# A change to a kernel

A Trainium2 kernel in Tile for eight cores. Each change is traced through the code before it is run; then its result is given, and at the end why.

## The inputs

From the reference program:

~~~python
kernel_name = 'mk_sandwich_d1_jaxref_r8_72153a'
~~~

The reference program's inputs, by name, type and shape, before any split over the cores:

~~~text
L0_attn_x: bfloat16 [2, 2048, 128]
L0_attn_wq: bfloat16 [128, 1024]
L0_attn_wk_down: bfloat16 [128, 64]
L0_attn_wv_down: bfloat16 [128, 64]
L0_attn_wk_up: bfloat16 [32, 128]
L0_attn_wv_up: bfloat16 [32, 128]
L0_attn_wo: bfloat16 [1024, 128]
L0_ffn_w1_w: bfloat16 [512, 128]
L0_ffn_w1_s: bfloat16 [512]
L0_ffn_w2_w: bfloat16 [512, 128]
L0_ffn_w2_s: bfloat16 [512]
L0_ffn_h1_w: bfloat16 [512, 512]
L0_ffn_h1_s: bfloat16 [512]
L0_ffn_h2_w: bfloat16 [512, 512]
L0_ffn_h2_s: bfloat16 [512]
L0_ffn_w3_w: bfloat16 [128, 512]
L0_ffn_w3_s: bfloat16 [128]
~~~

## The kernel

This version passes the check below. Parts that the changes do not touch are left out, as marked.

~~~python
import numpy as np
import concourse.bass as bass
import concourse.tile as tile
from concourse import mybir
from concourse.libnrt import PhysicalAddress, get_dma_mask_from_physical, logical_to_physical_core_id
ACT = mybir.ActivationFunctionType
ALU = mybir.AluOpType
F32 = mybir.dt.float32
BF16 = mybir.dt.bfloat16
EPS = 1e-5
SCALE = 128.0 ** -0.5
MASKED = -1e30
DEN_MIN, DEN_MAX = 1e-20, 1e20
def _mask(src, dst):
    return 0xFFFF if src == dst else get_dma_mask_from_physical(src, dst)
def _phys(arm, r):
    return logical_to_physical_core_id(arm.logical - arm.logical % 8 + r, arm.node_id_4)
def root_of(arm):
    dst = _phys(arm, 0)
    return PhysicalAddress.from_phys(dst, node_id=arm.node_id_4), _mask(_phys(arm, arm.logical % 8), dst)
def total_inc(arm):
# ... lines 22 to 27 stand in the diff
    out = outs[0]
    x = ins["L0_attn_x"]
    import contextlib
    ENG = [mybir.EngineType.PE, mybir.EngineType.Activation, mybir.EngineType.DVE, mybir.EngineType.Pool, mybir.EngineType.SP]
    st = contextlib.ExitStack()
    with st:
        cp = st.enter_context(tc.sbuf_pool(name="const", bufs=1))
        wk = st.enter_context(tc.sbuf_pool(name="work", bufs=2))
        pp = st.enter_context(tc.sbuf_pool(name="probs", bufs=6))
        ps_stack = contextlib.ExitStack()
        ps_v = st.enter_context(tc.psum_pool(name="ps_v", bufs=1))
        ps_m = st.enter_context(tc.psum_pool(name="ps_m", bufs=3))
        ps_s = ps_stack.enter_context(tc.psum_pool(name="ps_s", bufs=2))
# ... lines 41 to 43 left out
            return ps_m.tile(shape, dt, name="misc", tag="misc")
# ... lines 45 to 58 left out
        wn, sc = {}, {}
        for n in ("w1", "w2", "h1", "h2"):
            sc[n] = const([128, 4], BF16, f"{n}s")
            nc.sync.dma_start(out=sc[n][:], in_=ins[f"L0_ffn_{n}_s"].rearrange("(p t) -> p t", t=4))
# ... lines 63 to 68 left out
        for n in ("w1", "w2", "h1", "h2"):
# ... lines 70 to 74 left out
        order = tc.manual_schedule(engines={mybir.EngineType.PE, mybir.EngineType.Activation,
                                            mybir.EngineType.DVE, mybir.EngineType.Pool})
        order.__enter__()
        heat_ps = ps_v.tile([128, 512], F32, name="pv")
        def heat(k, n=512):
            for _ in range(k):
                PE.matmul(heat_ps[:, 0:n].rearrange("p (a q) -> p a q", q=128), lhsT=ident[:],
                          rhs=ident[:, None, :].to_broadcast([128, n // 128, 128]), start=True, stop=True)
# ... lines 83 to 94 left out
        gat = const([128, 4, 8, 128], BF16, "gat")
        res = const([128, 4, 128], BF16, "res")
        den_ok = const([128, 4, 8], BF16, "den_ok")
        ones = const([128, 1], BF16, "ones")
        n_ok = const([1, 1], mybir.dt.int32, "n_ok")
        V.memset(ident[:], 1.0)
        V.memset(epst[:], EPS)
        S.activation(warm[:, 0:1], epst[:], ACT.Sqrt)
        G.affine_select(out=ident[:], in_=ident[:], compare_op=ALU.is_equal, fill=0.0,
# ... lines 104 to 106 left out
        G.memset(ones[:], 1.0)
# ... lines 108 to 110 left out
        cidx = V.snap(V.partition_id() % 4, min_val=0, max_val=3)
        def late_consts():
            G.memset(wqk[:].bitcast(F32), 0.0)
            for j in range(4):
                G.memset(VL[j][:, :, :, 32:33], 1.0)
            for cp_ in range(4):
                blk = mask4[32 * cp_:32 * cp_ + 32]
                G.affine_select(out=blk, in_=blk, compare_op=ALU.is_ge, fill=MASKED,
                                base=-cp_, pattern=[[1, 4], [0, 4], [4, 32]], channel_multiplier=-4)
        def late_memsets():
            for t in range(1, 4):
                G.memset(dg[1][t][:].bitcast(F32)[:, :, :, 0:16 * t], 0.0)
        def gat_memset(j):
            G.memset(gat[:, j].bitcast(F32), 0.0)
# ... lines 125 to 131 left out
        def wku_trans():
            t = misc([128, 512], BF16)
            PE.transpose(t[:, 0:32], wku[:], ident[0:32, 0:32])
            S.copy(wkuT[:], t[:, 0:32])
        wqk_ps = []
        def wqk_mm(g):
            if g == 0:
                wqk_ps.append(misc([128, 2, 4, 32], F32))
# ... lines 140 to 146 left out
        wT = {n: const([128, 4, 128], BF16, f"{n}T") for n in ("w1", "w2", "w3")}
        for n in ("h1", "h2"):
            wT[n] = const([128, 4, 4, 128], BF16, f"{n}T")
        dg3 = const([128, 128], BF16, "dg_w3")
        cen = const([128, 128], BF16, "cen_w3")
        w2sh = const([128, 4], BF16, "w2sh")
        def scale_w(n, ts=range(4)):
            if n == "w3":
                G.tensor_tensor(dg3[:], ident[:], s3[:].to_broadcast([128, 128]), op=ALU.mult)
# ... lines 156 to 163 stand in the diff
                                op=ALU.mult)
        st0 = [const([128, 4, 6], F32, f"stt{j}") for j in range(4)]
        mv0 = [const([128, 4, 2], F32, f"mv0{j}") for j in range(4)]
        r0 = [const([128, 4], F32, f"r0{j}") for j in range(4)]
        xns = [const([128, 4, 128], BF16, f"xn{j}") for j in range(4)]
        xqTs = [const([128, 128], BF16, f"xqT{j}") for j in range(4)]
        xnTs = [const([128, 4, 4, 32], BF16, f"xnT{j}") for j in range(4)]
        def bn(j, cs):
# ... lines 172 to 176 left out
        def sqrt_rstd(j):
            S.activation(r0[j][:], mv0[j][:, :, 1], ACT.Sqrt, bias=epst[:, 0:1])
        def norm(j):
            for c in range(4):
                V.tensor_scalar(xns[j][:, c, :], x_sb[j][:, c, :], mv0[j][:, c, 0:1], r0[j][:, c:c + 1],
                                op0=ALU.subtract, op1=ALU.mult)
# ... lines 183 to 195 left out
        def qproj(j, split=False):
            qp = misc([128, 4, 128], F32)
            qb = misc([128, 4, 128], F32) if split else qp
# ... lines 199 to 202 left out
        def put_qt(j, qp, qb):
            if qp is not qb:
                S.copy(QT[j][:, 2:4], qb[:, 2:4])
# ... lines 206 to 216 left out
        def pool_rstd(j):
            e = wk.tile([128, 4], F32, name="e_ln0")
            V.tensor_scalar(e[:], mv0[j][:, :, 1], EPS, None, op0=ALU.add)
            G.tensor_tensor(r0[j][:], e[:], nhalf[:], op=ALU.pow)
# ... lines 221 to 223 left out
        hA = [hA01[:, :, 0], hA01[:, :, 1]] + [const([128, 4, 128], BF16, f"hA{j}")[:] for j in (2, 3)]
        hG = {}
        tail_pool = []
        def big():
            return tail_pool[0].tile([128, 4, 128], F32, name="big")
        def shifted_layer(fb):
# ... lines 230 to 251 left out
            def rstd(var, nm):
                r = new([128, 1], F32, nm)
                S.activation(r[:], var, ACT.Sqrt, bias=epst[:, 0:1])
# ... lines 255 to 265 left out
            with tc.For_i(0, 4) as j:
# ... lines 267 to 284 left out
                V.tensor_scalar(hi[:], mx[:], -1.0, None, op0=ALU.mult)
# ... lines 286 to 294 left out
                pvt = ps_v.tile([128, 512], F32, name="pv")
                pv = pvt[:, 0:264].rearrange("p (h e) -> p h e", h=8)
                for k in range(4):
                    for t in range(4):
                        P = pp.tile([128, 2, 4, 128], BF16, name="P")
# ... lines 300 to 309 left out
                rc, on = new([128, 8], F32, "rcf"), new([128, 8, 32], BF16, "onf")
# ... lines 311 to 321 left out
                x2, xf = new([128, 128], F32, "x2f"), new([128, 128], BF16, "xff")
                V.scalar_tensor_tensor(x2[:], ap_[:], r[:, 0:1], Xj[:], op0=ALU.mult, op1=ALU.add)
                mv, r = moments(x2[:], "b")
                V.tensor_scalar(xf[:], x2[:], mv[:, 0:1], r[:, 0:1], op0=ALU.subtract, op1=ALU.mult)
# ... lines 326 to 329 left out
                pa, pb = big(), big()
                for t in range(4):
                    PE.matmul(pa[:, t], lhsT=wT["w1"][:, t], rhs=xT[:], start=True, stop=True)
                    PE.matmul(pb[:, t], lhsT=wT["w2"][:, t], rhs=xT[:], start=True, stop=True)
                th, h = new([128, 4, 128], F32, "thf"), new([128, 4, 128], BF16, "hf")
                S.activation(th[:], pa[:], ACT.Tanh, scale=0.5)
                V.scalar_tensor_tensor(th[:], th[:], 1.0, pa[:], op0=ALU.add, op1=ALU.mult)
                V.tensor_tensor(h[:], th[:], pb[:], op=ALU.mult)
                for n in ("h1", "h2"):
                    ph = misc([128, 4, 128], F32)
                    mm4(ph, wT[n], h)
                    S.activation(h[:], ph[:], ACT.Gelu)
                pf = misc([128, 128], F32)
                for ti in range(4):
                    PE.matmul(pf[:], lhsT=h[:, ti], rhs=wT["w3"][:, ti], start=(ti == 0), stop=(ti == 3))
                r = moments(pf[:], "c")[1]
                V.scalar_tensor_tensor(res[:, bass.ds(j, 1)].rearrange("p o d -> p (o d)"), pf[:], r[:, 0:1], x2[:],
                                       op0=ALU.mult, op1=ALU.add)
# ... lines 348 to 353 left out
        N = len(steps)
        sps, Ps, pvs, ons = {}, {}, {}, {}
        def emit_s(n):
            j, jk, t, diag, first, last = steps[n]
            q0 = 32 * t if diag else 0
            w = 4 * (128 - q0)
            sps[n] = ps_s.tile([128, 2, 512], F32, name="sps")
            if diag:
                for g in range(2):
                    PE.matmul(sps[n][:, g, 0:w].rearrange("k (r q) -> k r q", r=4)[:, :, 0:32], lhsT=ident[:],
                              rhs=mask[:], start=True, stop=False, skip_group_check=True)
            for g in range(2):
                PE.matmul(sps[n][:, g, 0:w], lhsT=KT[jk][64 * g:64 * g + 64, t * 128:(t + 1) * 128],
                          rhs=QT[j][64 * g:64 * g + 64, :, q0:128], start=not diag, stop=True,
                          skip_group_check=diag)
        def emit_exp(n):
            j, jk, t, diag, first, last = steps[n]
            q0 = 32 * t if diag else 0
            w = 4 * (128 - q0)
            P = dg[j % 2][t] if diag else pp.tile([128, 2, 4, 128], BF16, name="P")
            Ps[n] = P
            S.activation(P[:, :, :, q0:128], sps[n][:, :, 0:w].rearrange("k g (r q) -> k g r q", r=4),
                         ACT.Exp, scale=SCALE)
        def emit_pv(n):
            j, jk, t, diag, first, last = steps[n]
            if first:
                pvs[j] = ps_v.tile([128, 512], F32, name="pv")
            pvt = pvs[j]
            pv = pvt[:, 0:264].rearrange("p (h e) -> p h e", h=8)
            for h in range(8):
                g, r = h // 4, h % 4
                PE.matmul(pv[:, h, :], lhsT=Ps[n][:, g, r, :], rhs=VL[jk][:, t, g, :],
                          start=(first and h == 0), stop=last, skip_group_check=True)
        def emit_dummy(j, k):
            PE.matmul(pvs[j][:, 264:512].rearrange("p (a q) -> p a q", a=2)[:, 0:k], lhsT=ident[:],
                      rhs=ident[:, None, 0:124].to_broadcast([128, k, 124]), start=False, stop=True, skip_group_check=True)
        def emit_on(j):
            pv = pvs[j][:, 0:264].rearrange("p (h e) -> p h e", h=8)
            rc = wk.tile([128, 8], F32, name="rc")
            V.reciprocal(rc[:], pv[:, :, 32])
            on = const([128, 8, 32], BF16, f"on{j}")
            V.tensor_tensor(on[:], pv[:, :, 0:32], rc[:, :, None].to_broadcast([128, 8, 32]), op=ALU.mult)
            ons[j] = on
        def emit_ok(j):
            pv = pvs[j][:, 0:264].rearrange("p (h e) -> p h e", h=8)
            big_enough = wk.tile([128, 8], BF16, name="big_enough")
            V.tensor_scalar(big_enough[:], pv[:, :, 32], DEN_MIN, None, op0=ALU.is_ge)
            V.scalar_tensor_tensor(den_ok[:, j], pv[:, :, 32], DEN_MAX, big_enough[:], op0=ALU.is_le, op1=ALU.mult)
# ... lines 402 to 407 left out
        heat(6)
# ... lines 409 to 418 left out
        S.activation(r1[:], mv1[:, 1:2], ACT.Sqrt, bias=epst[:, 0:1])
        S.copy(wqT[:, 0:4, :], t0[:])
        S.activation(warm[:, 1:2], epst[:], ACT.Exp)
# ... lines 422 to 424 left out
        heat(1, 256)
        wqk_mm(0)
        tp = trans(0)
        V.tensor_scalar(xq1[:], own(1), mv1[:, 0:1], r1[:, 0:1], op0=ALU.subtract, op1=ALU.mult)
        V.tensor_copy(xqTs[0][:], tp[:, bass.ds(cidx, 1), :].rearrange("p o q -> p (o q)"))
        wqk_mm(1)
        heat(2)
        V.tensor_copy(xnTs[0][:], tp[:].rearrange("d c (t p) -> d t c p", t=4))
        qq = qproj(0, True)
        kp = kproj(0)
        heat(1)
        put_qt(0, *qq)
        S.copy(KT[0][:, 0:128], kp[:, 0:128])
        V.tensor_copy(KT[0][:, 128:512], kp[:, 128:512])
        t1o = misc([128, 128], BF16)
        PE.transpose(t1o[:], xq1[:], ident[:])
# ... lines 441 to 507 stand in the diff
                env[key] = f(*a)
            return go
        def ln0_ops(j, nm, src, after, prio, fin_dur, fin, give=None):
            v, r = const([128, 1], F32, f"v{nm}{j}"), const([128, 1], F32, f"r{nm}{j}")
            sq = const([128, 129], BF16, f"sq{nm}{j}")
            k = f"{nm}{j}"
            op("sq" + k, "A", 250, lambda: S.activation(sq[:], src(), ACT.Square, scale=128 ** -0.5, accum_out=v[:]), after, prio)
            op("pw" + k, "G", 505, lambda: G.tensor_tensor(r[:], v[:], nhalf[:, 0:1], op=ALU.pow), ["sq" + k], prio)
            env["r", k] = r
            return op("fin" + k, "D", fin_dur, lambda: fin(v, r), ["pw" + k], prio, give=give)
        def eps_col(key):
            env[key] = misc([128, 512], F32)
            V.memset(env[key][:, 128:129], (128 * EPS) ** 0.5)
        def ln_ops(j, nm, src, after, prio, fin_dur, fin, give=None):
# ... lines 522 to 524 left out
            op("bn" + k, "D", 202, lambda: V.bn_stats(s6[:], src()), after, prio)
            op("ag" + k, "D", 75, lambda: V.bn_aggr(mv[:], s6[:]), ["bn" + k], prio)
            op("ep" + k, "D", 70, lambda: V.tensor_scalar(e[:], mv[:, 1:2], EPS, None, op0=ALU.add), ["ag" + k], prio)
            op("pw" + k, "G", 505, lambda: G.tensor_tensor(r[:], e[:], nhalf[:, 0:1], op=ALU.pow), ["ep" + k], prio)
            return op("fin" + k, "D", fin_dur, lambda: fin(mv, r), ["pw" + k], prio, give=give)
        def chunk_ops(j, dq, dk, own=False):
            if True:
                for c in range(4):
                    op(f"bn{j}{c}", "D", 202, lambda c=c: bn(j, [c]), prio=dq - 5)
                op(f"ag{j}", "D", 300, lambda: aggr(j), [f"bn{j}{c}" for c in range(4)], dq - 4)
                op(f"e0{j}", "D", 71, lambda: V.tensor_scalar(r0[j][:], mv0[j][:, :, 1], EPS, None, op0=ALU.add),
                   [f"ag{j}"], dq - 4)
                op(f"pw{j}", "G", 983, lambda: G.tensor_tensor(r0[j][:], r0[j][:], nhalf[:], op=ALU.pow), [f"e0{j}"], dq - 4)
            for c in range(4):
                op(f"nm{j}{c}", "D", 223,
                   lambda c=c: V.tensor_scalar(xns[j][:, c, :], x_sb[j][:, c, :], mv0[j][:, c, 0:1], r0[j][:, c:c + 1],
                                               op0=ALU.subtract, op1=ALU.mult), [f"pw{j}"], dq - 3)
            op(f"tr{j}", "P", 270, keep(f"tr{j}", trans, j), [f"nm{j}{c}" for c in range(4)], dq - 2, take=["misc"])
            if not own:
                op(f"xq{j}", "D", 131, lambda: V.tensor_copy(
                    xqTs[j][:], env[f"tr{j}"][:, bass.ds(cidx, 1), :].rearrange("p o q -> p (o q)")), [f"tr{j}"], dq - 2)
                op(f"q{j}", "P", 264, keep(f"q{j}", lambda: qproj(j)[0]), [f"xq{j}"], dq - 1, take=["misc"])
                op(f"Q{j}", "D", 600, lambda: V.tensor_copy(QT[j][:], env[f"q{j}"][:]), [f"q{j}"], dq - 1, give=["misc"])
            op(f"xn{j}", "D", 331, lambda: V.tensor_copy(
                xnTs[j][:], env[f"tr{j}"][:].rearrange("d c (t p) -> d t c p", t=4)),
               [f"tr{j}"] + ([] if own else [f"xq{j}"]), dk - 3, give=["misc"])
            op(f"k{j}", "P", 264, keep(f"k{j}", kproj, j), [f"xn{j}"], dk - 1, take=["misc"])
            op(f"K{j}", "D", 600, lambda: V.tensor_copy(KT[j][:], env[f"k{j}"][:]), [f"k{j}"], dk - 1, give=["misc"])
            op(f"v{j}", "P", 140, keep(f"v{j}", vproj, j), [f"xn{j}"], dk, take=["misc"])
            op(f"V{j}", "D", 331, lambda: put_vl(j, env[f"v{j}"]), [f"v{j}"], dk, give=["misc"])
        op("q1", "P", 264, keep("q1", lambda: qproj(1)[0]), prio=.2, take=["misc"])
        op("Q1", "D", 600, lambda: V.tensor_copy(QT[1][:], env["q1"][:]), ["q1"], .2, give=["misc"])
        op("v0", "P", 140, keep("v0", vproj, 0), prio=.5, take=["misc"])
        op("V0", "D", 331, lambda: put_vl(0, env["v0"]), ["v0"], 1.5, give=["misc"])
# ... lines 559 to 561 left out
        def wvo_t():
            env["wvot"] = misc([128, 512], BF16)
            PE.transpose(env["wvot"][:, 0:32], wvu[:], ident[0:32, 0:32])
        def wvo_mm():
            t = env["wvom"] = misc([128, 2, 128], F32)
# ... lines 567 to 570 left out
        op("wvot", "P", 70, wvo_t, prio=8, take=["misc"], ready=10500)
        op("wvoT", "D", 85, lambda: V.tensor_copy(wvuT[:], env["wvot"][:, 0:32]), ["wvot"], 8, give=["misc"])
        op("wvom", "P", 270, wvo_mm, ["wvoT"], 9, take=["misc"], ready=12200)
        op("wvor", "D", 331, lambda: V.tensor_reduce(wvo_m[:], env["wvom"][:], axis=mybir.AxisListType.X, op=ALU.add),
           ["wvom"], 10)
        op("wvos", "D", 70, lambda: V.tensor_scalar(wvo_m[:], wvo_m[:], -1.0 / 128, None, op0=ALU.mult), ["wvor"], 10)
        for g in range(2):
            op(f"wvo{g}", "D", 258, lambda g=g: V.tensor_scalar(wvo[:, g, :], env["wvom"][:, g, :], wvo_m[:, g:g + 1], None,
# ... lines 579 to 587 stand in the diff
                t = env[n, ti] = misc([128, 4, 128], BF16)
                for to in range(4):
                    s = wn[n][:, to, :]
                    if ti is not None:
                        s = s.rearrange("o (p t) -> o t p", t=4)[:, ti, :]
# ... lines 593 to 599 stand in the diff
            late = 34 if n == "h1" else 37
            sc_ = scale_ops(n, prio, 995, ready)
            for ti in range(4):
                op(f"{n}t{ti}", "P", 270, tr_w(n, ti), sc_, late + ti, take=["misc"])
                op(f"{n}{ti}", "D", 331, lambda n=n, ti=ti: V.tensor_copy(wT[n][:, ti], env[n, ti][:]), [f"{n}t{ti}"],
                   late + ti, give=["misc"])
        H = {n: [f"{n}{ti}" for ti in range(4)] for n in ("h1", "h2")}
        def w3_mm():
            t = env["w3t"] = misc([128, 4, 128], F32)
# ... lines 609 to 612 left out
        op("sc3", "G", 850, lambda: scale_w("w3"), prio=22, ready=16500)
        op("w3t", "P", 530, w3_mm, ["sc3"], 40, take=["misc"])
        op("w3", "D", 600, lambda: V.tensor_copy(wT["w3"][:], env["w3t"][:]), ["w3t"], 40, give=["misc"])
        for j in range(4):
            op(f"gat{j}", "G", 455, lambda j=j: gat_memset(j), prio=26 + j)
        def post_ops(j, p):
# ... lines 619 to 633 left out
            op(f"tpo{j}", "P", 135, tpo, [f"on{j}"], p(0), take=["misc"])
            op(f"onT{j}", "D", 200, lambda: V.tensor_copy(onT[:], env["tpo", j][:]), [f"tpo{j}"], p(1), give=["misc"])
            if j == 3:
                op("z", "D", 65, lambda: eps_col(("ap", 3)), ["on3"], p(2), take=["misc"])
            op(f"ap{j}", "P", 135, ap, [f"onT{j}", "wvo1"] + (["z"] if j == 3 else []), p(2), take=None if j == 3 else ["misc"])
            if j < 3:
                ln_ops(j, "l1", lambda: env["ap", j][:], [f"ap{j}"], p(3), 263, lambda mv, r: V.scalar_tensor_tensor(
                    x2s[j][:], env["ap", j][:], r[:, 0:1], x_sb[j][:, bass.ds(cidx, 1), :].rearrange("p o d -> p (o d)"),
                    op0=ALU.mult, op1=ALU.add), give=["misc"])
                ln_ops(j, "l2", lambda: x2s[j][:], [f"finl1{j}"], p(5), 256, lambda mv, r: V.tensor_scalar(
                    xf[:], x2s[j][:], mv[:, 0:1], r[:, 0:1], op0=ALU.subtract, op1=ALU.mult))
            else:
                mvx, xc, vxe = const([128, 2], F32, "mvx"), const([128, 128], F32, "xc"), const([128, 1], F32, "vxe")
                x2c, cj = const([128, 128], F32, "x2c"), const([128, 128], BF16, "cj")
                c2, va, vb, r2 = [const([128, 1], F32, n) for n in ("c2", "va", "vb", "r2")]
                op("mvx", "D", 70, lambda: V.tensor_copy(
                    mvx[:], mv0[j][:, bass.ds(cidx, 1), :].rearrange("p o s -> p (o s)")), [f"ag{j}"], 38)
                op("xc", "D", 256, lambda: V.tensor_scalar(xc[:], own(j), mvx[:, 0:1], None, op0=ALU.subtract), ["mvx"], 38)
                op("vxe", "D", 70, lambda: V.tensor_scalar(vxe[:], mvx[:, 1:2], 1.0 + EPS, None, op0=ALU.add), ["mvx"], 38)
# ... lines 653 to 663 stand in the diff
                   ["vab", "finl13"], p(3))
                op("x2", "D", 256, lambda: V.tensor_scalar(x2s[j][:], x2c[:], mvx[:, 0:1], None, op0=ALU.add),
                   ["finl13"], p(3) + 3)
            op(f"trx{j}", "P", 68, trx, [f"finl2{j}"], p(7), take=["misc"])
            op(f"xfT{j}", "D", 131, lambda: V.tensor_copy(xfT[j][:], env["trx", j][:]), [f"trx{j}"], p(8), give=["misc"])
        def up_mm(n, j, dst):
            for t in range(4):
                PE.matmul(dst[:, t, :], lhsT=wT[n][:, t, :], rhs=xfT[j][:], start=True, stop=True)
        def ffn_ops(j, p):
# ... lines 673 to 675 left out
                    env[n, "up", j] = misc([128, 4, 128], F32)
                    up_mm(n, j, env[n, "up", j])
                return go
            op(f"pa{j}", "P", 270, mm("w1"), [f"xfT{j}", "w1"], p(9), take=["misc"])
            op(f"pb{j}", "P", 270, mm("w2"), [f"xfT{j}", "w2", f"pa{j}"], p(11), take=["misc"])
            op(f"th{j}", "A", 480, lambda: S.activation(th[:], env["w1", "up", j][:], ACT.Tanh, scale=0.5), [f"pa{j}"], p(10))
            op(f"u{j}", "D", 602, lambda: V.scalar_tensor_tensor(u[:], th[:], 1.0, env["w1", "up", j][:], op0=ALU.add,
# ... lines 683 to 689 stand in the diff
            j, jk, t, diag, first, last = steps[n]
            w = 128 - 32 * t if diag else 128
            need = [f"Q{j}"] + ([f"K{jk}"] if jk else [])
            need = [a for a in need if a != "Q0"]
# ... lines 694 to 712 stand in the diff
        ffn_ops(1, lambda i: 15 + 1.2 * i)
        post_ops(2, lambda i: 26 + i)
        ffn_ops(2, lambda i: 26 + i)
        post_ops(3, lambda i: 38.5)
        op("table", "A", 1400, lambda: S.activation(warm[:, 0:1], epst[:], ACT.Gelu), [f"exp{N - 1}", "th0", "th1", "th2"], 41)
        def safe_mm():
            env["safe"] = misc([128, 512], F32)
            PE.matmul(env["safe"][0:1, 0:32], lhsT=ones[:], rhs=den_ok[:].rearrange("p j h -> p (j h)"), start=True, stop=True)
        n_okf = const([1, 1], F32, "n_okf")
        op("sf0", "P", 130, safe_mm, [f"ok{j}" for j in range(4)], 39.5, take=["misc"])
        op("sf1", "D", 98, lambda: V.tensor_reduce(n_okf[:], env["safe"][0:1, 0:32], axis=mybir.AxisListType.X, op=ALU.add),
           ["sf0"], 39.5, give=["misc"])
        op("sf2", "D", 69, lambda: V.tensor_copy(n_ok[:], n_okf[:]), ["sf1"], 39.5)
        gp = {n: const([128, 4, 2, 128], BF16, f"pair{n}") for n in ("h1", "h2")}
        go_ = {n: const([128, 4, 128], BF16, f"one{n}") for n in ("h1", "h2")}
        for n in ("h1", "h2"):
            hG[n, 0], hG[n, 1], hG[n, 2] = gp[n][:, :, 0], gp[n][:, :, 1], go_[n][:]
        def hid_ops(n, nm, w, src, after, prio, kind):
            def piece(to, tis):
                def go():
                    if 0 in tis and (to == 0 or w == 2 and to == 2):
                        env[nm] = (big()[:].rearrange("p (t s) q -> p t s q", t=2) if kind == "big" else
                                   misc([128, 4, 128], F32)[:] if kind == "misc" else
                                   ps_v.tile([128, 512], F32, name="pv")[:].rearrange("p (t q) -> p t q", t=4))
                        env[nm, to // 2] = env[nm]
                    for ti in tis:
                        PE.matmul(env[nm][:, to % 2 if w == 2 else to], lhsT=wT[n][:, ti, to, :], rhs=src[:, ti],
                                  start=(ti == 0), stop=(ti == 3))
                return go
            last = None
            for to in range(4):
                for tis in ([[0], [1], [2], [3]] if w == 2 else [[0, 1], [2, 3]]):
                    new = last is None or w == 2 and to == 2 and tis[0] == 0
                    last = op(f"{nm}{to}{tis[0]}", "P", 132, piece(to, tis), after + H[n] if last is None else [last], prio,
                              take=[kind] if new else None)
                if w == 2 and to % 2:
                    op(f"{nm}g{to}", "A", 480, lambda to=to: S.activation(gp[n][:, to - 1:to + 1], env[nm, to // 2], ACT.Gelu),
                       [last, "table"], prio, give=[kind])
            if w == 1:
                op(f"{nm}g3", "A", 480, lambda: S.activation(go_[n][:], env[nm], ACT.Gelu), [last, "table"], prio, give=[kind])
# ... lines 753 to 759 stand in the diff
                for ti in range(4):
                    PE.matmul(pf, lhsT=hG["h2", j][:, ti], rhs=wT["w3"][:, ti], start=(ti == 0), stop=(ti == 3))
            op(f"z{j}", "D", 65, lambda: eps_col(("pf", j)), after[:1], prio + 1, take=["misc"])
# ... lines 763 to 770 stand in the diff
                env[n, 3, i] = big() if kind == "big" else misc([128, 4, 128], F32)
                for t in range(2):
                    PE.matmul(env[n, 3, i][:, t, :], lhsT=wT[n][:, 2 * i + t, :], rhs=xfT[3][:], start=True, stop=True)
            return go
        for i in range(2):
            op(f"pa3{i}", "P", 132, up3("w1", i, "misc"), ["xfT3"], 38.5 + i / 100, take=["misc"])
        for i in range(2):
            op(f"pb3{i}", "P", 132, up3("w2", i, "big"), ["pa31"], 38.6 + i / 100, take=["big"])
        for i in range(2):
            hs = slice(2 * i, 2 * i + 2)
            op(f"th3{i}", "A", 264, lambda i=i: S.activation(th3[i][:], env["w1", 3, i][:, 0:2], ACT.Tanh, scale=0.5),
               [f"pa3{i}", "table"], 38.5 + i / 10)
            op(f"u3{i}", "D", 335, lambda i=i: V.scalar_tensor_tensor(u3[i][:], th3[i][:], 1.0, env["w1", 3, i][:, 0:2],
                                                                      op0=ALU.add, op1=ALU.mult),
               [f"th3{i}"], 38.5 + i / 10, give=["misc"])
# ... lines 786 to 804 stand in the diff
            def mm(a, tis, tos):
                def go():
                    if a == 0:
                        env[k, 0], env[k, 1] = big(), big()
                    for to, ti in [(to, ti) for to in tos for ti in tis] if a else [(to, ti) for ti in tis for to in tos]:
                        PE.matmul(env[k, to // 2][:, to % 2], lhsT=wT[n][:, ti, to, :], rhs=src[:, ti],
                                  start=(ti == 0 and to % 2 == 0), stop=(ti == 3), skip_group_check=True)
                return go
            op(k + "0", "P", 528, mm(0, [0, 1], range(4)), after[:1], 50, take=["big", "big"])
            op(k + "1", "P", 264, mm(1, [2, 3], [0, 1]), [k + "0"] + after, 50)
            op(k + "2", "P", 264, mm(2, [2, 3], [2, 3]), [k + "1"], 50)
            for i in range(2):
# ... lines 817 to 829 stand in the diff
                shifted_layer(fb)
            send(range(4))
        order.__exit__(None, None, None)
        for arm in tc.SwitchCoreId([mybir.EngineType.Pool]):
# ... lines 834 to 841 stand in the diff
~~~

## The check

Each version is built for the chip and then run in the instruction-level simulator with its race detector on. The run must end, and the outputs must be finite and agree with the reference within bounds. A version can fail by a data race, a semaphore race, a deadlock, NaN or inf, wrong values, a read of memory that it has not written, or a refusal by the build. The simulator fills memory that was never written with NaN and refuses most reads of bytes that still belong to an earlier tile. Tile gives a tile its slot at its first write; tiles of one tag take their slots in the order in which the code first writes them, while other ready work may be reordered; a deadlock over slots is found when the kernel is built. The race detector takes semaphore waits and drains, with what follows from them, as order. Queue order serves between TensorE's matmuls and transposes, except in the row-tile case below; on another engine it does not order a compute instruction's write after an earlier compute instruction's read, whatever the distance. It also counts as data races, when nothing orders them, two engines on one PSUM bank and 32-partition quadrant, reads included; two matmuls from different row tiles of one tiling mode into one bank and quadrant; and two Pool instructions in which different Q7 cores both read or both write the same 16 partitions, the cores being counted from each operand's start partition. A wait on an engine's compute instruction covers its earlier compute instructions. Most reads of SBUF or PSUM bytes last written under another tensor's name are refused, padding included.

## Change 1, to the kernel above

~~~diff
--- before.py
+++ after.py
@@ -22,6 +22,27 @@
     return sum(_mask(_phys(arm, r), _phys(arm, 0)).bit_count() for r in range(8))
 def input_shard_spec():
     return {"L0_attn_x": ("core_a", None, None)}
+ORDER = """
+gat2 gat0 w2sh gat3 gat1 exp0 bn13 bn11 q1 bn10 v0 bn12 exp1 Q1 +1 +1 S2 ag1 exp2 +2 +1 +1 S3 e01 bn23 pw1 bn20 exp3 +1
+S4 bn22 V0 wvot exp4 S5 wvoT bn21 pv0 nm12 pv1 nm10 pv2 exp5 nm11 pv3 nm13 S6 ag2 e02 wvom scw13 exp6 on0 tr1 scw20 S7
+xn1 pw2 tpo0 ok0 exp7 k1 onT0 pv4 bn33 pv5 scw21 K1 pv6 sch12 v1 pv7 nm22 S8 V1 nm23 S9 scw23 nm20 exp8 nm21 sch20 bn32
++2 +1 +1 tr2 wvor exp9 xq2 +1 +1 S10 wvos xn2 sch23 q2 exp10 wvo0 k2 wvo1 pv8 pv9 Q2 sc3 ap0 pv10 bnl10 S11 K2 scw10 S12
+exp11 scw22 v2 exp12 agl10 epl10 pv11 pwl10 on1 S13 w2t exp13 sch10 ok1 S14 finl10 pv12 bnl20 exp14 scw11 S15 V2 sch21
+pv13 bn31 tpo1 bn30 +1 exp15 S16 agl20 onT1 epl20 ag3 pwl20 ap1 mvx pv14 exp16 e03 S17 xc pw3 finl20 pv15 bnl11 trx0
+exp17 vxe agl11 S18 xfT0 epl11 scw12 nm33 pv16 nm31 pwl11 w1t exp18 nm30 nm32 pv17 sch13 w1 S19 finl11 S20 exp19 bnl21
+tr3 sch22 agl21 pa0 epl21 xq3 pv18 exp20 xn3 S21 pwl21 w2 exp21 v3 pv19 sch11 q3 finl21 pv20 Q3 S22 th0 S23 u0 exp22
+pv21 exp23 trx1 S24 xfT1 pv22 V3 pa1 exp24 S25 pv23 k3 exp25 on2 S26 h2t3 ok2 exp26 S27 h23 pv24 K3 pb0 exp27 pv25 pv26
+hA0 tpo2 S28 th1 onT2 S29 exp28 u1 ap2 h1t0 pv27 bnl12 exp29 h1t1 agl12 epl12 pv28 h11 S30 pwl12 h10 S31 exp30 finl12
+pv29 bnl22 pb1 exp31 pv30 agl22 epl22 hA1 S32 pwl22 +1 +1 S33 exp32 finl22 trx2 S34 exp33 xfT2 pa2 pb2 exp34 S35 th2 S36
+exp35 h2t2 h22 pv31 pv32 pv33 exp36 u2 pv34 S37 h1t3 hA2 exp37 S38 h13 h2t0 +1 exp38 S39 h20 h1t2 pv35 exp39 pv36 h12
+pv37 pv38 oneA00 oneA02 oneA10 table pv39 oneA12 oneA20 on3 oneA22 oneA30 oneA32 pairA00 pairA01 z tpo3 ok3 pairA02
+pairA03 oneAg3 onT3 pairA10 pairA11 pairA12 ap3 sf0 pairA13 sql13 pairA20 sf1 pairA21 pairAg1 pwl13 pairA22 sf2 cov
+pairA23 pairA30 pairA31 pairA32 va pairA33 vb h2t1 pairAg3 finl13 w3t vab h21 finl23 pairB00 pairB01 x2 pairB02 trx3
+pairB03 xfT3 pairB10 pairB11 w3 pairB12 pa30 pairB13 pa31 th30 pb30 pb31 th31 pairB20 u30 pairB21 pairBg1 pairB22
+pairB23 u31 pairB30 pairB31 hA30 pairB32 pairB33 hA31 pairBg3 | oneB00 oneB02 oneB10 z1 oneB12 z0 oneB20 out1 out0 sql31
+lasth10 sql30 pwl31 lasth11 pwl30 lasth12 finl31 lasth1g0 oneB22 oneB30 lasth1g1 oneB32 finl30 lasth20 oneBg3 send01
+lasth21 lasth22 z2 lasth2g0 out2 lasth2g1 z3 sql32 out3 pwl32 sql33 finl32 pwl33 finl33
+"""
 def kernel(tc, ins, outs):
     nc = tc.nc
     V, S, G, PE = nc.vector, nc.scalar, nc.gpsimd, nc.tensor
@@ -156,8 +177,6 @@
                 G.memset(cen[:], -1.0 / 128)
                 G.tensor_tensor(cen[:], cen[:], s3[:].to_broadcast([128, 128]), op=ALU.mult)
                 return
-            if n == "w2" and 0 in ts:
-                G.tensor_scalar(w2sh[:], sc[n][:], 0.5, None, op0=ALU.mult)
             sv = w2sh if n == "w2" else sc[n]
             for t in ts:
                 G.tensor_tensor(wn[n][:, t, :], wn[n][:, t, :], sv[:, t:t + 1].to_broadcast([128, wn[n].shape[2]]),
@@ -441,67 +460,24 @@
         emit_s(0)
         V.tensor_copy(xqTs[1][:], t1o[:])
         emit_s(1)
-        LAT = {"PA": 200, "PD": 200, "AP": 175, "AD": 155, "DP": 165, "DA": 160, "DG": 155, "GD": 70, "GP": 120,
-               "AG": 70, "DD": 127, "AA": 130, "GG": 100, "PP": 0}
-        free = {"P": 8450, "A": 8020, "D": 8220, "G": 5000}
-        bufs = {"misc": [8350, 7300, 8250], "sps": [], "pv": [0], "big": []}
-        waiting, done, uid = [], {}, [0]
-        def op(name, eng, dur, fn, after=(), prio=0, take=None, give=None, ready=0, lat=None):
-            uid[0] += 1
-            waiting.append(dict(name=name, eng=eng, dur=dur, fn=fn, after=after, prio=prio, take=take, give=give,
-                                ready=ready, id=uid[0]))
+        ops, phase, live = {}, [0], [None]
+        def op(name, eng, dur, fn, after=(), prio=0, take=None, give=None, ready=0, live=None):
+            ops[name] = dict(name=name, eng=eng, dur=dur, fn=fn, after=list(after), prio=prio, take=take or [],
+                             give=give or [], ready=ready, live=live, phase=phase[0])
             return name
-        def start_of(o):
-            t = max(free[o["eng"]], o["ready"])
-            if o["eng"] == "P" and (o["name"][0] == "S") != rows[0]:
-                t = max(t, drained[0])
-            for a in o["after"]:
-                e, end = done.get(a.strip("~"), (None, 0))
-                if e is None:
-                    return None
-                t = max(t, end + (0 if a[0] == "~" else LAT.get(e + o["eng"], 150)))
-            for k in set(o["take"] or ()):
-                need = o["take"].count(k)
-                if len(bufs[k]) < need:
-                    return None
-                t = max(t, sorted(bufs[k])[need - 1])
-            return t
-        live, rows, drained = [None], [False], [0]
-        def schedule(until=None):
-            while waiting and (until is None or until not in done):
-                cand = {}
-                for o in waiting:
-                    t = start_of(o)
-                    if t is not None:
-                        cand.setdefault(o["eng"], []).append((t, o["prio"], o["id"], o))
-                assert cand, [(o["name"], o["after"], o["take"]) for o in waiting]
-                eng = min(cand, key=lambda e: min(c[0] for c in cand[e]))
-                tol = {"P": 90, "A": 60, "D": 60, "G": 250}[eng]
-                for t, p, _, o in sorted(cand[eng], key=lambda c: c[:3]):
-                    if not any(p2 < p and t + o["dur"] > max(t2, t) + tol for t2, p2, _, o2 in cand[eng]):
-                        break
-                if eng == "P" and t - free["P"] > 170 and live[0] != "none":
-                    k = 2 if t - free["P"] > 280 else 1
+        emitted = set()
+        def emit(tokens):
+            for tok in tokens:
+                if tok[0] == "+":
                     if live[0] is None:
-                        heat(1, 128 * k)
+                        heat(1, 128 * int(tok[1:]))
                     else:
-                        emit_dummy(live[0], k)
-                    free["P"] += 55 * k
+                        emit_dummy(live[0], int(tok[1:]))
                     continue
-                waiting.remove(o)
+                o = ops[tok]
+                assert all(a.strip("~") in emitted or a.strip("~") in ("S0", "S1") for a in o["after"]), tok
+                emitted.add(tok)
                 o["fn"]()
-                end = t + o["dur"]
-                free[eng] = end
-                if eng == "P":
-                    rows[0], drained[0] = o["name"][0] == "S", end + 109
-                done[o["name"]] = (eng, end)
-                for k in (o["take"] or ()):
-                    bufs[k].remove(min(bufs[k]))
-                for g in (o["give"] or ()):
-                    bufs[g].append(end + 170)
-                trace(o, t)
-        def trace(o, t):
-            pass
         env = {}
         def keep(key, f, *a):
             def go():
@@ -579,9 +555,11 @@
                                                                op0=ALU.add), ["wvos"] + (["wvo0"] if g else []), 10,
                give=["misc"] if g else None)
         def scale_ops(n, prio, dur, ready):
-            names = []
+            names, first = [], []
+            if n == "w2":
+                first = [op("w2sh", "G", 182, lambda: G.tensor_scalar(w2sh[:], sc[n][:], 0.5, None, op0=ALU.mult), prio=prio)]
             for t in range(4):
-                names.append(op(f"sc{n}{t}", "G", dur, lambda t=t: scale_w(n, [t]), prio=prio, ready=ready))
+                names.append(op(f"sc{n}{t}", "G", dur, lambda t=t: scale_w(n, [t]), first, prio, ready=ready))
             return names
         def tr_w(n, ti=None):
             def go():
@@ -593,7 +571,7 @@
                     PE.transpose(t[:, to, :], s, ident[:])
             return go
         for n, prio, ready in (("w1", 8, 12600), ("w2", 11, 13000)):
-            sc_ = scale_ops(n, prio, 355 + (46 if n == "w2" else 0), ready)
+            sc_ = scale_ops(n, prio, 355, ready)
             op(n + "t", "P", 270, tr_w(n), sc_, prio + 8, take=["misc"])
             op(n, "D", 331, lambda n=n: V.tensor_copy(wT[n][:], env[n, None][:]), [n + "t"], prio + 8, give=["misc"])
         for n, prio, ready in (("h1", 14, 14500), ("h2", 20, 16100)):
@@ -653,11 +631,11 @@
                 ln0_ops(j, "l1", lambda: env["ap", j][:, 0:129], [f"ap{j}", "table"], p(3), 263, lambda v, r: V.scalar_tensor_tensor(
                     x2c[:], env["ap", j][:, 0:128], r[:, 0:1], xc[:], op0=ALU.mult, op1=ALU.add), give=["misc"])
                 op("cov", "D", 263, lambda: V.scalar_tensor_tensor(cj[:], env["ap", j][:, 0:128], 2.0 / 128, xc[:], op0=ALU.mult,
-                                                                   op1=ALU.mult, accum_out=c2[:]), [f"ap{j}", "xc"], p(3))
+                                                                   op1=ALU.mult, accum_out=c2[:]), ["sql13", "xc"], p(3))
                 r = env["r", "l13"]
-                op("va", "D", 72, lambda: V.tensor_scalar(va[:], r[:], -EPS, c2[:, 0:1], op0=ALU.mult, op1=ALU.add),
+                op("va", "D", 130, lambda: V.tensor_scalar(va[:], r[:], -EPS, c2[:, 0:1], op0=ALU.mult, op1=ALU.add),
                    ["pwl13", "cov"], p(3) - .2)
-                op("vb", "D", 72, lambda: V.tensor_scalar(vb[:], va[:], r[:, 0:1], vxe[:, 0:1], op0=ALU.mult, op1=ALU.add),
+                op("vb", "D", 190, lambda: V.tensor_scalar(vb[:], va[:], r[:, 0:1], vxe[:, 0:1], op0=ALU.mult, op1=ALU.add),
                    ["va", "vxe"], p(3) - .2)
                 op("vab", "G", 505, lambda: G.tensor_tensor(r2[:], vb[:], nhalf[:, 0:1], op=ALU.pow), ["vb"], p(3))
                 op("finl23", "D", 256, lambda: V.tensor_scalar(xf[:], x2c[:], r2[:, 0:1], None, op0=ALU.mult),
@@ -683,7 +661,6 @@
                                                                  op1=ALU.mult), [f"th{j}"], p(11), give=["misc"])
             op(f"hA{j}", "D", 602, lambda: V.tensor_tensor(hA[j], u[:], env["w2", "up", j][:], op=ALU.mult),
                [f"u{j}", f"pb{j}"], p(12), give=["misc"])
-        done["S0"], done["S1"] = ("P", 7750), ("P", 8500)
         ends = [n for n in range(N) if steps[n][5]]
         offs = [n for n in range(N) if not steps[n][3]]
         for n in range(N):
@@ -694,19 +671,18 @@
             if n > 1:
                 op(f"S{n}", "P", 50 + int(1.67 * w) + (180 if diag else 0), lambda n=n: emit_s(n), [f"~S{n - 1}"] + need, n - 1,
                    take=["sps"])
-            after = [f"S{n}"] + ([f"~exp{n - 1}"] if n else [])
+            after = [f"S{n}"] + ([f"~exp{n - 1}"] if n else []) + ([f"~gat{i}" for i in range(4)] if n == N - 1 else [])
             if not diag and offs.index(n) >= 6:
                 after.append(f"pv{offs[offs.index(n) - 6]}")
-            op(f"exp{n}", "A", 52 + int(6.66 * w), lambda n=n: emit_exp(n), after, n, give=["sps"])
-            after = [f"exp{n}", f"V{jk}"] + ([f"pv{n - 1}"] if n else []) + ([f"ok{j - 1}"] if first and j else [])
+            op(f"exp{n}", "A", 52 + int(6.66 * w), lambda n=n: emit_exp(n), after, n, give=["sps"] if n < N - 1 else ["big"] * 4)
+            after = [f"exp{n}", f"V{jk}"] + ([f"pv{n - 1}"] if n else [])
             def pv(n=n, j=j, last=last):
                 emit_pv(n)
-                live[0] = "none" if last else j
-            op(f"pv{n}", "P", 195, pv, after, n + 2.5)
+                live[0] = j
+            op(f"pv{n}", "P", 195, pv, after, n + 2.5, live="none" if last else j, take=["pv"] if first else None)
             if last:
                 op(f"on{j}", "D", 590, lambda j=j: emit_on(j), [f"pv{n}"], n + 1 if j < 3 else 38)
-                op(f"ok{j}", "D", 280, lambda j=j: emit_ok(j), [f"on{j}"], n + 1 if j < 3 else 39, give=["pv"] if j == 3 else None)
-        bufs["pv"] = []
+                op(f"ok{j}", "D", 280, lambda j=j: emit_ok(j), [f"on{j}"], n + 1 if j < 3 else 39, give=["pv"])
         post_ops(0, lambda i: 8 + 1.2 * i)
         ffn_ops(0, lambda i: 8 + 1.2 * i)
         post_ops(1, lambda i: 15 + 1.2 * i)
@@ -753,7 +729,6 @@
         hid_ops("h1", "oneA", 1, hA[2], ["hA2"], 42, "misc")
         hid_ops("h1", "pairA", 2, hA01, ["hA0", "hA1"], 43, "big")
         hid_ops("h2", "pairB", 2, gp["h1"], ["pairAg1", "pairAg3"], 44, "big")
-        hid_ops("h2", "oneB", 1, go_["h1"], ["oneAg3"], 46, "pv")
         def out_ops(j, after, prio):
             def mm():
                 pf = env["pf", j][:, 0:128]
@@ -763,8 +738,6 @@
             op(f"out{j}", "P", 264, mm, after + ["w3", f"z{j}"], prio)
             return ln0_ops(j, "l3", lambda: env["pf", j][:, 0:129], [f"out{j}"], prio + .1, 263, lambda mv, r: V.scalar_tensor_tensor(
                 res[:, j, :], env["pf", j][:, 0:128], r[:, 0:1], x2s[j][:], op0=ALU.mult, op1=ALU.add), give=["misc"])
-        out_ops(0, ["pairBg1", "pairBg3"], 45)
-        out_ops(1, ["pairBg1", "pairBg3"], 47)
         th3, u3 = [[const([128, 2, 128], F32, f"{n}3{i}") for i in range(2)] for n in ("th", "u")]
         def up3(n, i, kind):
             def go():
@@ -786,19 +759,6 @@
             op(f"hA3{i}", "D", 335, lambda i=i, hs=hs: V.tensor_tensor(hA[3][:, hs], u3[i][:], env["w2", 3, i][:, 0:2],
                                                                      op=ALU.mult),
                [f"u3{i}", f"pb3{i}"], 38.65 + i / 10, give=["big"])
-        schedule(f"exp{N - 1}")
-        ps_stack.close()
-        tail_pool.append(st.enter_context(tc.psum_pool(name="ps_t", bufs=4)))
-        bufs["big"] = [done[f"exp{N - 1}"][1] + 170] * 4
-        cc = st.enter_context(tc.collective(replica_groups=[list(range(8))], shared_outs=[gat[:]], sems=4))
-        schedule()
-        safe = nc.values_load(n_ok[0:1, 0:1], min_val=0, max_val=4096, engines=ENG)
-        def send(js):
-            for arm in tc.SwitchCoreId([mybir.EngineType.Pool]):
-                root, emask = root_of(arm)
-                for j in js:
-                    cc.remote_dma(gat[:, j, arm.logical % 8, :], res[:, j, :], remote_sem=cc.sems[j],
-                                  pid=root.pnc, routing_id=root.rid, dma_engine_mask=emask)
         def hid3_ops(n, src, after):
             g = const([128, 4, 128], BF16, f"last{n}")
             k = "last" + n
@@ -817,13 +777,32 @@
                 op(f"{k}g{i}", "A", 264, lambda i=i: S.activation(g[:, 2 * i:2 * i + 2], env[k, i][:, 0:2], ACT.Gelu),
                    [f"{k}{i + 1}"], 50, give=["big"])
             return g[:], [f"{k}g0", f"{k}g1"]
+        phase[0] = 1
+        g, a = hid3_ops("h1", hA[3], ["hA30", "hA31"])
+        hG["h2", 3], a = hid3_ops("h2", g, a)
+        hid_ops("h2", "oneB", 1, go_["h1"], ["oneAg3"], 46, "pv")
+        out_ops(0, ["pairBg1", "pairBg3"], 45)
+        out_ops(1, ["pairBg1", "pairBg3"], 47)
+        out_ops(2, ["oneBg3"], 51)
+        out_ops(3, a, 50)
+        op("send01", "G", 800, lambda: send([0, 1]), ["finl30", "finl31"], 49)
+        before, inside = [part.split() for part in ORDER.split("|")]
+        def send(js):
+            for arm in tc.SwitchCoreId([mybir.EngineType.Pool]):
+                root, emask = root_of(arm)
+                for j in js:
+                    cc.remote_dma(gat[:, j, arm.logical % 8, :], res[:, j, :], remote_sem=cc.sems[j],
+                                  pid=root.pnc, routing_id=root.rid, dma_engine_mask=emask)
+        assert sorted(t for t in before + inside if t[0] != "+") == sorted(ops)
+        cut = before.index(f"exp{N - 1}") + 1
+        emit(before[:cut])
+        ps_stack.close()
+        tail_pool.append(st.enter_context(tc.psum_pool(name="ps_t", bufs=4)))
+        cc = st.enter_context(tc.collective(replica_groups=[list(range(8))], shared_outs=[gat[:]], sems=4))
+        emit(before[cut:])
+        safe = nc.values_load(n_ok[0:1, 0:1], min_val=0, max_val=4096, engines=ENG)
         with tc.If(safe >= 4096, preferred_fallthrough_block=True) as fast:
-            g, a = hid3_ops("h1", hA[3], ["hA30", "hA31"])
-            hG["h2", 3], a = hid3_ops("h2", g, a)
-            out_ops(2, ["oneBg3"], 51)
-            out_ops(3, a, 50)
-            send([0, 1])
-            schedule()
+            emit(inside)
             send([2, 3])
         with fast.Else():
             with tc.sbuf_pool(name="shifted", bufs=1) as fb:
@@ -834,8 +813,8 @@
             if arm.logical % 8 == 0:
                 for j in range(4):
                     cc.wait_inc(cc.sems[j], total_inc(arm), acquire=[gat[:, j]])
-        if True:
-            for j in range(4):
+        for j in range(4):
+            if True:
                 nc.sync.dma_start(
                     out=out.rearrange("b (j i c) d -> j i b (c d)", j=4, i=128)[j],
                     in_=gat[:, j].rearrange("i (b c) d -> i b (c d)", b=2))
~~~

### Trace

1. The hunks, in order.
 - `ORDER`: a literal list of op names, with `+k` fillers and one `|`.
 - `scale_w`: drops its `w2sh` write.
 - The list scheduler (`start_of`, `schedule`, `bufs`, `done`) becomes `ops` and `emit`, which calls functions in token order.
 - `scale_ops`: adds op `w2sh` on Pool, ahead of `scw20` to `scw23`.
 - `cov` now follows `sql13`; the `va`/`vb` durations change.
 - `exp39` gains `~gat0..3`; the first `pv` of a row loses its `ok{j-1}` edge; `ok{j}` gives `pv`.
 - `oneB`, `out_ops(0..3)`, the `last*` ops and `send01` now run inside the `If`; `send` and the `ps_t`/`cc` opening move.
 - The final loop swaps `if True` and `for`.

2. Does the assert `sorted(...) == sorted(ops)` hold? Steps run 4 + 8 + 12 + 16 = 40, as `pv23 … ok2 … pv24` and `pv39 … on3` confirm. Names checked in groups:
 - `S2`–`S39`, `exp0`–`39`, `pv0`–`39`; `scw10`–`13`, `scw20`–`23`, `sch10`–`13`, `sch20`–`23`; `h1t*`/`h1*`, `h2t*`/`h2*`.
 - `bn1*`, `bn2*`, `bn3*`; `gat0`–`3`; `w2sh`; `sf0`–`2`; `mvx xc vxe cov va vb vab x2`; `z`, `z0`–`z3`; `send01`.
 Each appears once. `chunk_ops(1, own)` makes no `xq1`, and none is listed. The calls at 559-561 are left out; the listed names fit them.

3. Does any token come before its `after`?
 - `w2sh` is third and `scw20` comes far later; `scw22` precedes `w2t`, and `scw12` precedes `w1t`.
 - `bn30` precedes `ag3`, then `e03 pw3 nm33 … tr3 xq3 xn3`.
 - `h12` precedes `oneA00`, and `h21` precedes `pairB00`. `table` follows `exp39` and `th2`, and precedes `oneAg3`.
 - `sql13`, `pwl13`, `cov`, `va`, `vb`, `finl13`, `vab`, `finl23` are in legal order.
 - Inside: `finl31 … finl30 … send01`; `lasth1g1` precedes `lasth21`; `oneBg3` precedes `z2`; `lasth2g1 z3 … out3`.
 No assertion fires on the printed edges.

4. `w2sh`: who writes it before `scw20` reads `sv[:, t:t+1]`? The op on Pool does, from `sc["w2"]`, loaded by the early DMA. The tensor and bytes are the same, and Tile sees the write followed by the read. Every printed `scale_w("w2")` comes through `scale_ops`.

5. PSUM `misc` has three slots. Does any take come when all three are held, with the release later in the order? Live counts by hand:
 - `q1` 1, `v0` 2, `Q1` 1, `V0` 0, `wvot` 1, `wvoT` 0, `wvom` 1, `tr1` 2, `xn1` 1, `tpo0` 2, `k1` 3, `onT0` 2, `K1` 1.
 - Middle: `v1` 2, `V1` 1, `tr2` 2, `xn2` 1, `q2` 2, `k2` 3, `wvo1` 2, `Q2` 1, `ap0` 2, `K2` 1, `v2` 2, `w2t` 3, `finl10` 2, `V2` 1, `tpo1` 2, `onT1` 1, `ap1` 2, `trx0` 3, `xfT0` 2, `w1t` 3, `w1` 2, `finl11` 1, `tr3` 2, `pa0` 3, `xn3` 2, `w2` 1, `v3` 2, `q3` 3, `Q3` 2, `u0` 1.
 - Then `trx1` 2, `xfT1` 1, `V3` 0, `pa1` 1, `k3` 2, `h2t3` 3, `h23` 2, `K3` 1, `pb0` 2, `hA0` 1, `tpo2` 2, `onT2` 1, `u1` 0, `ap2` 1, `h1t0` 2, `h1t1` 3, `h11` 2, `h10` 1, `finl12` 0.
 - Late: `pa2`, `pb2`, `h2t2` reach 3, then `h22` 2, `u2` 1, `h1t3` 2, `hA2` 1, `h13` 0; `oneA00` 1, `z` 2, `tpo3` 3, `oneAg3` 2, `onT3` 1, `sf0` 2, `sf1` 1, `h2t1` 2, `finl13` 1, `w3t` 2, `h21` 1, `trx3` 2, `xfT3` 1, `w3` 0, `pa30`, `pa31` 2, `u31` 0.
 - Inside: `z1 z0` 2, freed by `finl31` and `finl30`; `z2 z3` 2.
 It never exceeds three, and each release precedes the next need in one total order, so no slot cycle forms.

6. `sps` has two slots: `S(n)` must follow `exp(n-2)`. `exp0 … S2`; `exp7 … S8 … S9` needs `exp7`; `exp18 … S19 … S20` needs `exp18`; `exp31 … S32` has `pv30` between, and `S33` needs `exp31`; `exp38 S39`. All hold. For `P` with six buffers, `exp35` needs `pv25`, and `exp36` needs `pv26`, both earlier.

7. `ps_v` has one slot. With the `ok{j-1}` edge gone, can `pv4` overwrite row 0's sums before `emit_ok(0)`? The list has `ok0 … pv4`, `ok1 … pv12`, `ok2 … pv24`, and the tile's release depends on all its accessors. The suspicion closes on the list.

8. Fillers: `heat` writes `heat_ps`, which loses its slot at `pv0`. All `+` tokens before `pv0` run with `live[0] is None`; later ones use `emit_dummy(live[0])`. Rows end at `pv3`, `pv11`, `pv23`, `pv39`; no `+` lies between one of these and the next row's first `pv`. The dummies use columns 264 to 511 with `start=False` after the row's start matmul has cleared the bits, so columns 0 to 263 stay intact.

9. `big`, four slots in `ps_t`: `cut` lies after `exp39`, the last reader of `sps`, so `ps_stack.close()` precedes the first `pairA00`. Counts: `pairA` 2 down to 0; `pairB00` 1, `pb30` 2, `pb31` 3, `pairB20` 4, then down to 0; `lasth1` takes 2, and `lasth2` at most 2 more. Banks are 1 + 3 + 4 = 8 in either phase.

10. `cov` and `sql13` both read the `ap3` bank, DVE and ACT. Would that be a collision? Tile serializes any same-bank pair of two engines within a tensor, and the list also puts `sql13` first. `finl13` comes after `cov`, so the tile is live for both.

11. Work moved into the `If`: does `Else` still have everything? `For_i(0, 4)` there writes all four `res` columns and `send(range(4))` sends them. In the fast branch `send01` follows `finl30`/`finl31` and `send([2, 3])` follows `finl33`, so each `cc.sems[j]` gets one send per core on either path. `oneB00` takes `ps_v` after `ok3`, whose reads precede the branch.

12. `send01` nests a Pool-only `SwitchCoreId` in mid-body, with PSUM tiles open on PE and ACT. Pool has no PSUM port, and the arm touches only `gat` and `res`. The base version nested the same switch in the same `If`. Root `gat` memsets are the first Pool tokens, ahead of the collective, so remote rows cannot be zeroed later.

13. Late-bound names: `send` and `cc` exist before `emit(inside)`; `pv` binds `n, j, last` as defaults. The calls of `hid3_ops` rebind `g` and `a`, but the printed `wvo` lambdas bind `g=g`, and the lambda inside `hid3_ops` uses that function's own `g`. The final loop is the same DMA set.

14. Nothing found fails. The riskiest access is the first write of each new row in the single `ps_v` slot, closed by `ok{j-1}` standing before it in the list; next is the mid-body switch in step 12. The forecast is a pass.

Verdict before the run: it passes the check (chance of passing: 82 in 100).

### Result

The version passed the check.

## Why change 1 passed

A near version read memory that it had not written, or went out of bounds:

~~~text
concourse.bass_interp.WorkerFailure: Worker process crashed during simulation: 1 (exit code 1), 2 (exit code 1), 3 (exit code 1), 4 (exit code 1), 5 (exit code 1), 6 (exit code 1), 7 (exit code 1), 8 (exit code 1)
Worker 1 raised RuntimeError: Attempt to read data for sbuf tensor w2sh_212 (id: 70) accessed memory that's uninitialized
(The other workers' errors are in this exception's `raised`, and on stderr.)
~~~

From that version to this one (the hunks that bear on the fault; 2 others are left out):

~~~diff
--- before.py
+++ after.py
@@ -24,23 +24,23 @@
     return {"L0_attn_x": ("core_a", None, None)}
 ORDER = """
-gat3 gat2 gat1 gat0 exp0 bn12 bn13 q1 bn10 v0 bn11 exp1 Q1 +1 +1 S2 ag1 exp2 +2 +1 +1 S3 e01 bn22 pw1 bn23 exp3 +2 +1
-wvot bn20 S4 wvoT V0 S5 exp4 bn21 pv0 nm13 pv1 nm10 pv2 nm12 pv3 exp5 nm11 wvom on0 tr1 scw10 S6 xn1 scw22 S7 ok0 exp6
-scw12 k1 ag2 v1 scw23 e02 pv4 K1 pv5 pw2 exp7 pv6 V1 +1 +1 S8 wvor scw11 S9 nm20 exp8 nm23 scw13 wvos pv7 nm21 scw21 w1t
-nm22 wvo0 tpo0 sch22 exp9 S10 w1 onT0 tr2 wvo1 exp10 sch23 pv8 bn30 ap0 xq2 pv9 xn2 q2 pv10 bnl10 k2 scw20 Q2 S11 sch21
-agl10 K2 S12 exp11 w2t exp12 epl10 bn32 pwl10 pv11 bn33 v2 finl10 S13 sch11 S14 exp13 on1 ok1 sch13 tpo1 exp14 onT1 S15
-V2 pv12 pv13 bnl20 sch12 exp15 ap1 agl20 S16 epl20 bn31 ag3 pv14 pwl20 exp16 mvx pv15 e03 finl20 pw3 S17 w2 exp17 +1
-trx0 S18 vxe xfT0 xc sc3 nm31 pv16 pa0 exp18 nm33 nm30 pv17 S19 nm32 sch10 exp19 bnl11 tr3 agl11 pv18 epl11 xq3 S20
-pwl11 xn3 exp20 sch20 +1 +1 S21 finl11 q3 exp21 bnl21 v3 pv19 agl21 V3 pv20 S22 epl21 th0 Q3 pwl21 S23 exp22 pv21 u0
-exp23 S24 finl21 pb0 pv22 exp24 trx1 hA0 pv23 S25 xfT1 on2 h2t2 exp25 S26 h22 tpo2 k3 onT2 exp26 pa1 K3 pb1 S27 th1 ok2
-S28 exp27 u1 ap2 pv24 pv25 bnl12 pv26 exp28 agl12 S29 epl12 hA1 h2t1 pwl12 pv27 exp29 h21 pv28 S30 finl12 bnl22 +1 S31
-exp30 agl22 epl22 pv29 h1t3 pwl22 exp31 S32 finl22 pv30 h13 trx2 exp32 S33 xfT2 +1 S34 exp33 pv31 pa2 pv32 exp34 S35 th2
-S36 exp35 u2 pv33 h2t3 pv34 h1t2 h23 exp36 pv35 S37 h12 h1t0 exp37 pv36 S38 h10 pb2 exp38 S39 hA2 h1t1 exp39 pv37 pv38
-h11 h2t0 oneA00 oneA02 h20 oneA10 table pv39 oneA12 oneA20 on3 oneA22 oneA30 oneA32 pairA00 pairA01 z tpo3 ok3 pairA02
-pairA03 oneAg3 onT3 pairA10 pairA11 ap3 pairA12 pairA13 sql13 pairA20 pairA21 pairAg1 pwl13 pairA22 cov pairA23 pairA30
-pairA31 pairA32 va sf0 vb pairA33 w3t sf1 sf2 pairAg3 vab finl13 finl23 pairB00 pairB01 x2 pairB02 trx3 pairB03 xfT3
-pairB10 pairB11 w3 pairB12 pa31 pb30 pa30 th31 pb31 pairB13 th30 pairB20 u31 pairB21 pairBg1 pairB22 pairB23 u30 pairB30
-pairB31 hA31 pairB32 pairB33 hA30 pairBg3 | oneB00 oneB02 oneB10 z1 oneB12 z0 out1 out0 sql31 lasth10 sql30 pwl31 oneB20
-lasth11 pwl30 finl31 lasth12 lasth1g0 oneB22 oneB30 finl30 lasth1g1 oneB32 lasth20 send01 oneBg3 lasth21 lasth22 z2
-lasth2g0 out2 lasth2g1 z3 sql32 out3 pwl32 sql33 finl32 pwl33 finl33
+gat2 gat0 w2sh gat3 gat1 exp0 bn13 bn11 q1 bn10 v0 bn12 exp1 Q1 +1 +1 S2 ag1 exp2 +2 +1 +1 S3 e01 bn23 pw1 bn20 exp3 +1
+S4 bn22 V0 wvot exp4 S5 wvoT bn21 pv0 nm12 pv1 nm10 pv2 exp5 nm11 pv3 nm13 S6 ag2 e02 wvom scw13 exp6 on0 tr1 scw20 S7
+xn1 pw2 tpo0 ok0 exp7 k1 onT0 pv4 bn33 pv5 scw21 K1 pv6 sch12 v1 pv7 nm22 S8 V1 nm23 S9 scw23 nm20 exp8 nm21 sch20 bn32
++2 +1 +1 tr2 wvor exp9 xq2 +1 +1 S10 wvos xn2 sch23 q2 exp10 wvo0 k2 wvo1 pv8 pv9 Q2 sc3 ap0 pv10 bnl10 S11 K2 scw10 S12
+exp11 scw22 v2 exp12 agl10 epl10 pv11 pwl10 on1 S13 w2t exp13 sch10 ok1 S14 finl10 pv12 bnl20 exp14 scw11 S15 V2 sch21
+pv13 bn31 tpo1 bn30 +1 exp15 S16 agl20 onT1 epl20 ag3 pwl20 ap1 mvx pv14 exp16 e03 S17 xc pw3 finl20 pv15 bnl11 trx0
+exp17 vxe agl11 S18 xfT0 epl11 scw12 nm33 pv16 nm31 pwl11 w1t exp18 nm30 nm32 pv17 sch13 w1 S19 finl11 S20 exp19 bnl21
+tr3 sch22 agl21 pa0 epl21 xq3 pv18 exp20 xn3 S21 pwl21 w2 exp21 v3 pv19 sch11 q3 finl21 pv20 Q3 S22 th0 S23 u0 exp22
+pv21 exp23 trx1 S24 xfT1 pv22 V3 pa1 exp24 S25 pv23 k3 exp25 on2 S26 h2t3 ok2 exp26 S27 h23 pv24 K3 pb0 exp27 pv25 pv26
+hA0 tpo2 S28 th1 onT2 S29 exp28 u1 ap2 h1t0 pv27 bnl12 exp29 h1t1 agl12 epl12 pv28 h11 S30 pwl12 h10 S31 exp30 finl12
+pv29 bnl22 pb1 exp31 pv30 agl22 epl22 hA1 S32 pwl22 +1 +1 S33 exp32 finl22 trx2 S34 exp33 xfT2 pa2 pb2 exp34 S35 th2 S36
+exp35 h2t2 h22 pv31 pv32 pv33 exp36 u2 pv34 S37 h1t3 hA2 exp37 S38 h13 h2t0 +1 exp38 S39 h20 h1t2 pv35 exp39 pv36 h12
+pv37 pv38 oneA00 oneA02 oneA10 table pv39 oneA12 oneA20 on3 oneA22 oneA30 oneA32 pairA00 pairA01 z tpo3 ok3 pairA02
+pairA03 oneAg3 onT3 pairA10 pairA11 pairA12 ap3 sf0 pairA13 sql13 pairA20 sf1 pairA21 pairAg1 pwl13 pairA22 sf2 cov
+pairA23 pairA30 pairA31 pairA32 va pairA33 vb h2t1 pairAg3 finl13 w3t vab h21 finl23 pairB00 pairB01 x2 pairB02 trx3
+pairB03 xfT3 pairB10 pairB11 w3 pairB12 pa30 pairB13 pa31 th30 pb30 pb31 th31 pairB20 u30 pairB21 pairBg1 pairB22
+pairB23 u31 pairB30 pairB31 hA30 pairB32 pairB33 hA31 pairBg3 | oneB00 oneB02 oneB10 z1 oneB12 z0 oneB20 out1 out0 sql31
+lasth10 sql30 pwl31 lasth11 pwl30 lasth12 finl31 lasth1g0 oneB22 oneB30 lasth1g1 oneB32 finl30 lasth20 oneBg3 send01
+lasth21 lasth22 z2 lasth2g0 out2 lasth2g1 z3 sql32 out3 pwl32 sql33 finl32 pwl33 finl33
 """
 def kernel(tc, ins, outs):
@@ -178,6 +178,4 @@
                 G.tensor_tensor(cen[:], cen[:], s3[:].to_broadcast([128, 128]), op=ALU.mult)
                 return
-            if n == "w2" and 0 in ts:
-                G.tensor_scalar(w2sh[:], sc[n][:], 0.5, None, op0=ALU.mult)
             sv = w2sh if n == "w2" else sc[n]
             for t in ts:
@@ -558,7 +556,9 @@
                give=["misc"] if g else None)
         def scale_ops(n, prio, dur, ready):
-            names = []
+            names, first = [], []
+            if n == "w2":
+                first = [op("w2sh", "G", 182, lambda: G.tensor_scalar(w2sh[:], sc[n][:], 0.5, None, op0=ALU.mult), prio=prio)]
             for t in range(4):
-                names.append(op(f"sc{n}{t}", "G", dur, lambda t=t: scale_w(n, [t]), prio=prio, ready=ready))
+                names.append(op(f"sc{n}{t}", "G", dur, lambda t=t: scale_w(n, [t]), first, prio, ready=ready))
             return names
         def tr_w(n, ti=None):
~~~

The riskiest place is the halved scale `w2sh`. Every `scale_w("w2", [t])` reads `sv[:, t:t + 1]` from it, so it must be written before whichever of the four pieces is emitted first.

In the near version the write sat inside piece 0 (`if n == "w2" and 0 in ts`), and its list ran `scw22`, `scw23`, `scw21`, then `scw20`. `scw22` therefore read column 2 of a tile nobody had written. The message names tensor `w2sh_212` as uninitialized; it does not name the instruction, so `scw22` is likely, as the first reader in the code. The assert in `emit` could not object, because the four pieces had no edge to the writer.

Here the write is an op of its own, `op("w2sh", "G", 182, ...)`. `first` makes it an `after` of all four pieces, and it stands third in `ORDER`, before `scw20`, `scw21`, `scw23`, `scw22`. Its source `sc["w2"]` is loaded by the early DMA. A list placing a piece before it would now stop at `emit`'s assert.

The earlier kernel was safe for another reason: among w2 pieces of equal priority and readiness, `sorted(cand[eng], key=lambda c: c[:3])` tried the lowest id, piece 0, first.

The rule, that such a read of unwritten memory is refused, comes from the message.

The trace in hindsight. The forecast was right. Step 4 decided it, with step 3: `w2sh` has its own writer, emitted before every w2 piece.

Step 12 is false in "Root `gat` memsets are the first Pool tokens": the list begins `gat2 gat0 w2sh gat3 gat1`, so `w2sh` stands third. Its conclusion survives, since all four precede `exp39` and the collective opens after that, now also required by `~gat{i}`.

The recount of `misc` in step 5 stands: the peak is three. Step 14 ranked the `ps_v` slot as riskiest; the near version broke at `w2sh`, which step 4 had closed.

Step 6's pairs for `P` and step 2's calls rest partly on left-out lines. The pass settles the doubts on slots, since a deadlock over slots is found when the kernel is built; it settles the nested switch for the simulator only, and on a chip that is not run.

To carry over. When a fixed emission list replaces a scheduler, look for a shared tile written inside one of several sibling ops, and check that its write precedes whichever sibling the list puts first and is an explicit dependency of all of them.
